# A change to a kernel

A Trainium2 kernel in raw Bass. Each change is traced through the code before it is run; then its result is given, and at the end why.

## The inputs

From the reference program:

~~~python
kernel_name = 'mk_macaron_d2_jaxref_r8_6a3c23'
~~~

The reference program's inputs, by name, type and shape:

~~~text
L0_attn_hidden_states: float32 [1, 1024, 512]
L0_attn_Wq: float32 [512, 4096]
L0_attn_bq: float32 [4096]
L0_attn_Wk: float32 [512, 4096]
L0_attn_bk: float32 [4096]
L0_attn_Wv: float32 [512, 4096]
L0_attn_bv: float32 [4096]
L0_attn_Wo: float32 [4096, 512]
L0_attn_bo: float32 [512]
L0_attn_gq: float32 [4096]
L0_attn_gk: float32 [4096]
L0_ffn_w12: float32 [1024, 512]
L0_ffn_b12: float32 [1024]
L0_ffn_w3: float32 [512, 512]
L0_ffn_b3: float32 [512]
L1_attn_Wq: float32 [4096, 512]
L1_attn_bq: float32 [4096]
L1_attn_Wk: float32 [1024, 512]
L1_attn_bk: float32 [1024]
L1_attn_Wv: float32 [1024, 512]
L1_attn_bv: float32 [1024]
L1_attn_Wo: float32 [512, 4096]
L1_attn_M: float32 [8, 128, 128]
L1_attn_z: float32 [8, 128]
L1_ffn_w_gate: float32 [1376, 512]
L1_ffn_w_up: float32 [1376, 512]
L1_ffn_w_down: float32 [512, 1376]
~~~

## The kernel

This version passes the check below. Parts that the changes do not touch are left out, as marked.

~~~python
from contextlib import ExitStack
import concourse.bass as bass
from concourse import mybir
F32 = mybir.dt.float32
F32R = mybir.dt.float32r
ALU = mybir.AluOpType
ACT = mybir.ActivationFunctionType
AX = mybir.AxisListType
P = 128
TOK = 1024
DM = 512
NT = TOK // P
KB = DM // P
HALF = 512
# ... lines 15 to 25 left out
NGROUPS = HEADS // GROUP
# ... lines 27 to 30 left out
QSCALE = 128.0
# ... lines 32 to 40 left out
def wait(eng, sem, value):
    if isinstance(value, int) and value <= 0:
        return
    eng.wait_ge(sem, value)
# ... lines 45 to 53 left out
        self.ln = LayerNormBuffers(nc, ctx)
# ... lines 55 to 108 left out
class Prefetch:
# ... lines 110 to 132 left out
    def high(self, act):
        act.wait_ge(self.s_in, 16)
        self.nc.scalar.activation(self.first.hi[:, :self.n], self.first.raw[:, :self.n], ACT.Copy)\
            .then_inc(self.s_hi, 1)
    def low(self, eng, engine):
        eng.wait_ge(self.s_hi, 1)
        engine.tensor_tensor(self.first.lo[:, :self.n], self.first.raw[:, :self.n],
                                     self.first.hi[:, :self.n], ALU.subtract).then_inc(self.s_lo, 1)
# ... lines 141 to 148 left out
class ValuePrefetch:
# ... lines 150 to 155 left out
    def high(self, act):
        act.wait_ge(self.s_in, 16)
        self.nc.scalar.activation(self.weights.hi[:], self.weights.raw[:], ACT.Copy).then_inc(self.s_hi, 1)
    def low(self, eng, engine):
        eng.wait_ge(self.s_hi, 1)
        engine.tensor_tensor(self.weights.lo[:], self.weights.raw[:], self.weights.hi[:], ALU.subtract)\
            .then_inc(self.s_lo, 1)
# ... lines 163 to 175 left out
class LayerNorm:
    STEPS = NT + 3
    def __init__(self, core, ctx, tag, banks, prefetch, ahead, ahead_at=NT, keep=None, sign=1.0):
        self.ahead_at, self.keep, self.sign = ahead_at, keep, sign
        self.prefetch, self.first_products = prefetch, ahead(core)
# ... lines 181 to 183 left out
        def sem(name):
            return core.semaphore(f"{tag}_ln_{name}")
# ... lines 186 to 189 left out
        self.s_centred = sem("centred")
    def _psum(self, t):
        return self.core.bank(self.banks[t % len(self.banks)]).rearrange("p (k n) -> p k n", k=KB)
    def vector_first(self, v, k):
        t = k - 1
        if 0 <= t < NT:
            v.wait_ge(self.s_sd, t + 1)
            self.nc.vector.reciprocal(self.r0[:, t:t + 1], self.sd[:, t:t + 1]).then_inc(self.s_r0, 1)
    def vector(self, v, k):
        self.moments(v, k)
        self.normalise(v, k)
    def moments(self, v, k):
        nc = self.nc
        if k < NT:
            nc.vector.bn_stats(out=self.stats[:, k, :], in_=self.core.x[:, k, :]).then_inc(self.s_stats, 1)
            v.wait_ge(self.s_stats, k + 1)
            nc.vector.bn_aggr(out=self.meanvar[:, k, :], in_=self.stats[:, k, :]).then_inc(self.s_aggr, 1)
    def normalise(self, v, k):
        nc = self.nc
        t = k - 2
        if 0 <= t < NT:
            v.wait_ge(self.s_rstd, t + 1)
            wait(v, self.s_T, t - 1)
            nc.vector.tensor_scalar(self.xn[:, t % 2, :], self.core.x[:, t, :], self.meanvar[:, t, 0:1],
                                    self.rstd[:, t:t + 1], ALU.subtract, ALU.mult).then_inc(self.s_xn, 1)
        for t in [k - 3] if k < NT else {NT + 1: [NT - 3], NT + 2: [NT - 2, NT - 1]}.get(k, []):
            if t >= 0:
                self.low(v, t)
    def low(self, v, t):
        v.wait_ge(self.s_hi, t + 1)
        self.nc.vector.tensor_tensor(self.lo[:, :, t * P:(t + 1) * P], self._psum(t),
                                     self.hi[:, :, t * P:(t + 1) * P], ALU.subtract).then_inc(self.s_lo, 1)
    def gpsimd(self, pool, k):
        self.variance(pool, k)
        self.newton(pool, k)
    def variance(self, pool, k):
        nc = self.nc
        if k < NT:
            pool.wait_ge(self.s_aggr, k + 1)
            nc.gpsimd.tensor_scalar(self.var[:, k:k + 1], self.meanvar[:, k, 1:2], LN_EPS, None, ALU.add)\
                .then_inc(self.s_var, 1)
    def newton(self, pool, k):
        nc = self.nc
        t = k - 1
        if 0 <= t < NT:
            c = slice(t, t + 1)
            pool.wait_ge(self.s_r0, t + 1)
            nc.gpsimd.tensor_tensor(self.corr[:, c], self.var[:, c], self.r0[:, c], ALU.mult).then_inc(self.s_corr, 1)
            pool.wait_ge(self.s_corr, 3 * t + 1)
            nc.gpsimd.tensor_tensor(self.corr[:, c], self.corr[:, c], self.r0[:, c], ALU.mult)\
                .then_inc(self.s_corr, 1)
            pool.wait_ge(self.s_corr, 3 * t + 2)
            nc.gpsimd.tensor_scalar(self.corr[:, c], self.corr[:, c], -0.5 * self.sign, 1.5 * self.sign,
                                    ALU.mult, ALU.add)\
                .then_inc(self.s_corr, 1)
            pool.wait_ge(self.s_corr, 3 * t + 3)
            nc.gpsimd.tensor_tensor(self.rstd[:, c], self.r0[:, c], self.corr[:, c], ALU.mult)\
                .then_inc(self.s_rstd, 1)
    def scalar(self, act, k):
        self.high(act, k)
        self.root(act, k)
# ... lines 251 to 258 left out
    def centred(self, act, t):
        act.wait_ge(self.s_aggr, t + 1)
        wait(act, self.s_T, t - 1)
        self.nc.scalar.activation(self.xn[:, t % 2, :], self.core.x[:, t, :], ACT.Identity, scale=-1.0,
                                  bias=self.meanvar[:, t, 0:1]).then_inc(self.s_centred, 1)
    def scaled(self, act, t, done=None, n=None):
        act.wait_ge(done or self.s_rstd, n or t + 1)
        act.wait_ge(self.s_centred, t + 1)
        self.nc.scalar.activation(self.xn[:, t % 2, :], self.xn[:, t % 2, :], ACT.Copy,
                                  scale=self.rstd[:, t:t + 1]).then_inc(self.s_xn, 1)
    def high(self, act, k):
        t = k - 3
        if 0 <= t < NT:
            act.wait_ge(self.s_T, t + 1)
            self.nc.scalar.activation(self.hi[:, :, t * P:(t + 1) * P], self._psum(t), ACT.Copy)\
                .then_inc(self.s_hi, 1)
    def root(self, act, k):
        if k < NT:
            act.wait_ge(self.s_var, k + 1)
            self.nc.scalar.activation(self.sd[:, k:k + 1], self.var[:, k:k + 1], ACT.Sqrt).then_inc(self.s_sd, 1)
# ... lines 279 to 287 left out
    def transposed(self, pe, t):
        pe.wait_ge(self.s_xn, t + 1)
        wait(pe, self.s_lo if self.keep is None else self.s_kept, t + 1 - len(self.banks))
        for b in range(KB):
            last = self.nc.tensor.transpose(self._psum(t)[:, b, :], self.xn[:, t % 2, b * P:(b + 1) * P],
                                            self.core.ident[:])
        last.then_inc(self.s_T, 1)
    def first_part(self, pe, j, k0, k1):
        self._ahead(pe, j, k0, k1)
    def _ahead(self, pe, j, k0, k1):
        if j < len(self.first_products):
            out, pairs = self.first_products[j]
            pe.wait_ge(self.s_lo, NT // NH)
            pe.wait_ge(self.prefetch.s_lo, 1)
# ... lines 302 to 327 left out
def setup_block(core, ins, following, ahead):
    nc, ln = core.nc, core.ln
    SIZE = NT // NH
    with ExitStack() as ctx:
# ... lines 332 to 335 left out
        s_xn, s_T, s_hi, s_lo = (core.semaphore(f"setup_{n}") for n in ("xn_done", "transposed", "hi_done", "lo_done"))
        prefetch = Prefetch(core, ctx, "setup", following)
# ... lines 338 to 344 left out
        def _(sp):
            for t in range(NT):
                sp.dma_start(core.x[:, t, :], ins["x"][t * P:(t + 1) * P, :]).then_inc(loaded[t], 16)
                if t == SIZE - 1:
                    prefetch.load_first(sp)
            prefetch.load_second(sp)
            prefetch.load_third(sp)
# ... lines 352 to 359 left out
        def _(v):
            def moments(t):
                v.wait_ge(loaded[t], 16)
                nc.vector.bn_stats(out=ln.stats[:, t, :], in_=core.x[:, t, :]).then_inc(s_stats, 1)
                v.wait_ge(s_stats, t + 1)
                nc.vector.bn_aggr(out=ln.meanvar[:, t, :], in_=ln.stats[:, t, :]).then_inc(s_aggr, 1)
            def variances(i):
                c = batch(i)
                v.wait_ge(s_aggr, SIZE * (i + 1))
                nc.vector.tensor_scalar(ln.var[:, c], ln.meanvar[:, c, 1], LN_EPS, None, ALU.add).then_inc(s_var, 1)
            def roots(i):
# ... lines 371 to 374 left out
                nc.vector.tensor_tensor(ln.corr[:, c], ln.var[:, c], ln.r0[:, c], ALU.mult).then_inc(s_corr, 1)
                v.wait_ge(s_corr, 2 * i + 1)
                nc.vector.scalar_tensor_tensor(out=ln.corr[:, c], in0=ln.corr[:, c], scalar=-0.5, in1=ln.r0[:, c],
                                               op0=ALU.mult, op1=ALU.mult).then_inc(s_corr, 1)
                v.wait_ge(s_corr, 2 * i + 2)
                nc.vector.scalar_tensor_tensor(out=ln.rstd[:, c], in0=ln.corr[:, c], scalar=1.5, in1=ln.r0[:, c],
                                               op0=ALU.add, op1=ALU.mult).then_inc(s_rstd, 1)
            def normalise(t):
                v.wait_ge(s_rstd, t // SIZE + 1)
                wait(v, s_T, t - 1)
                nc.vector.tensor_scalar(ln.xn[:, t % 2, :], core.x[:, t, :], ln.meanvar[:, t, 0:1],
                                        ln.rstd[:, t:t + 1], ALU.subtract, ALU.mult).then_inc(s_xn, 1)
            def low(t):
                v.wait_ge(s_hi, t + 1)
                nc.vector.tensor_tensor(ln.lo[:, :, t * P:(t + 1) * P], psum(t), ln.hi[:, :, t * P:(t + 1) * P],
                                        ALU.subtract).then_inc(s_lo, 1)
            for t in range(SIZE):
                moments(t)
# ... lines 393 to 396 left out
            prefetch.low(v, nc.vector)
            normalise(2)
            normalise(3)
            low(0)
            low(1)
            moments(4)
            low(2)
            low(3)
            for t in range(5, NT):
                moments(t)
# ... lines 407 to 411 left out
            low(4)
            normalise(7)
            for t in range(5, NT):
                low(t)
        @block.scalar
        def _(act):
            def root(i):
                c = batch(i)
                act.wait_ge(s_var, i + 1)
                nc.scalar.activation(ln.sd[:, c], ln.var[:, c], ACT.Sqrt).then_inc(s_sd, 1)
            def high(t):
                act.wait_ge(s_T, t + 1)
                nc.scalar.activation(ln.hi[:, :, t * P:(t + 1) * P], psum(t), ACT.Copy).then_inc(s_hi, 1)
            root(0)
            prefetch.high(act)
            for t in range(SIZE):
                high(t)
            root(1)
            for t in range(SIZE, NT):
                high(t)
        @block.tensor
        def _(pe):
            def transposed(t):
                pe.wait_ge(s_xn, t + 1)
                wait(pe, s_lo, t - 3)
                for b in range(KB):
                    last = nc.tensor.transpose(psum(t)[:, b, :], ln.xn[:, t % 2, b * P:(b + 1) * P], core.ident[:])
                last.then_inc(s_T, 1)
            def first(j):
                out, pairs = first_products[j]
                pe.wait_ge(s_lo, SIZE)
                pe.wait_ge(prefetch.s_lo, 1)
# ... lines 444 to 451 left out
def ffn0_block(core, ins, tag, following, ahead, weights=None):
    nc = core.nc
    x, xT = core.x, core.ln
    with ExitStack() as ctx:
        def sb(name, shape, dt=F32):
            return ctx.enter_context(nc.sbuf_tensor(f"{tag}_{name}", shape, dt))
        def sem(name):
            return core.semaphore(f"{tag}_{name}")
        prefetch = ValuePrefetch(core, tag, weights, following[0]) if weights else Prefetch(core, ctx, tag, following)
        ln = LayerNorm(core, ctx, tag, (6, 7), prefetch, ahead, keep=weights.xT if weights else None)
# ... lines 462 to 476 left out
        biased, down_done, added, left_in = sem("biased"), sem("down_done"), sem("added"), sem("left_in")
# ... lines 478 to 482 left out
        def _(sp):
# ... lines 484 to 489 left out
            if not prefetch.early:
                sp.wait_ge(up_done, NH * (MB0 - 1) - 1)
                sp.wait_ge(w_lo_done, MB0 - 1)
            prefetch.load(sp)
            if weights:
# ... lines 495 to 499 left out
                sp.wait_ge(prefetch.s_lo, 1)
# ... lines 501 to 504 left out
        def _(pool):
            pool.wait_ge(b3_in, 16)
            nc.gpsimd.tensor_tensor(b3[:], b3[:], core.half.broadcast_to([P, DM]), ALU.mult).then_inc(biased, 1)
            pool.wait_ge(biased, 1)
            for u, (mb, th) in enumerate(units):
                nc.gpsimd.tensor_tensor(x[:, u, :], x[:, u, :], b3[:], ALU.add).then_inc(biased, 1)
# ... lines 511 to 520 left out
        def _(v):
            for u, (mb, th) in enumerate(units):
# ... lines 523 to 529 left out
                if u == (len(units) - 2 if prefetch.early else len(units) - 1):
                    prefetch.low(v, nc.vector)
                v.wait_ge(sig_done, u + 1)
                nc.vector.scalar_tensor_tensor(out=gated[:, u % 2, :], in0=x1, scalar=b12[:, mb:mb + 1],
                                               in1=sig[:, u % 2, :], op0=ALU.add, op1=ALU.mult)\
# ... lines 535 to 537 left out
                nc.vector.scalar_tensor_tensor(out=h[:, u % 2, :], in0=x2, scalar=b12[:, MB0 + mb:MB0 + mb + 1],
                                               in1=gated[:, u % 2, :], op0=ALU.add, op1=ALU.mult)\
                    .then_inc(h_done, 1)
            for k in range(ln.STEPS):
                ln.vector_first(v, k)
                if k < NT:
                    v.wait_ge(down_done, k + 1)
                    v.wait_ge(biased, k + 2)
                    nc.vector.scalar_tensor_tensor(out=x[:, k, :], in0=core.bank(4 + k % 2), scalar=0.5,
                                                   in1=x[:, k, :], op0=ALU.mult, op1=ALU.add).then_inc(added, 1)
                    v.wait_ge(added, k + 1)
                ln.vector(v, k)
        @block.scalar
        def _(act):
# ... lines 552 to 560 left out
            for u, (mb, th) in enumerate(units):
# ... lines 562 to 565 left out
                if u == (len(units) - 3 if prefetch.early else len(units) - 1):
                    prefetch.high(act)
# ... lines 568 to 580 left out
        def _(pe):
# ... lines 582 to 599 left out
            for k in range(ln.STEPS):
                if k < NT:
                    pe.wait_ge(h_lo_done, NH * (MB0 - 1) + k * P // HALF + 1)
                    wait(pe, added, k - 1)
                    down(k, range(MB0 - 1 if k < 2 else 0, MB0)).then_inc(down_done, 1)
                ln.tensor(pe, k)
def qkv_block(core, ins, scratch, values):
    nc = core.nc
    with ExitStack() as ctx:
        def sb(name, shape, dt=F32):
            return ctx.enter_context(nc.sbuf_tensor(f"qkv_{name}", shape, dt))
        def sem(name):
            return core.semaphore(f"qkv_{name}")
        QUADS, UNITS, EARLY, WITHIN, BODY = 4, 8, 5, 1, 6
# ... lines 614 to 618 left out
        LAST = NGROUPS * QUADS
# ... lines 620 to 708 left out
        def _(sp):
# ... lines 710 to 736 left out
            def body(g):
# ... lines 738 to 765 left out
                if is_last(g):
# ... lines 767 to 769 left out
                    sp.wait_ge(p3_done, LAST)
# ... lines 771 to 783 left out
        def _(pool):
            def sums_of_weights(g, j, fourth):
# ... lines 786 to 795 left out
                nc.gpsimd.tensor_tensor(s[0], a21, a22, ALU.add).then_inc(s_made, 1)
# ... lines 797 to 799 left out
            def add_square(g, j, kind):
# ... lines 801 to 804 left out
                nc.gpsimd.tensor_tensor(part, part, sq[square(0, j, kind) % 4], ALU.add).then_inc(acc_done, 1)
            def add_output_bias(t):
                pool.wait_ge(bo_in, 16)
                nc.gpsimd.tensor_tensor(core.x[:, t, :], core.x[:, t, :], bo, ALU.add).then_inc(bo_added, 1)
# ... lines 809 to 839 left out
        def _(act):
# ... lines 841 to 859 left out
            def shared(g, j, kind):
                n, m = nth(g, j), square(g, j, kind)
                act.wait_ge(c_done[kind], g * QUADS + j + 1)
                if is_query(j):
                    wait(act, q_stored[kind], n * 32)
                    nc.scalar.activation(q_hi[kind][:], res[kind][:], ACT.Copy,
                                         scale=gain_now[:, head(j, kind):head(j, kind) + 1]).then_inc(q_hi_done, 1)
# ... lines 867 to 944 left out
            for t in range(AHEAD):
                c = slice(t, t + 1)
                act.wait_ge(bias_done, t + 1)
                nc.scalar.activation(core.acc[:, t, :], core.ps[t][:], ACT.Exp, bias=core.nbias[:, c],
                                     scale=core.rq[:, c], accum_out=core.sums[:, c])
        @block.vector
        def _(v):
            def low(g, j, done, n, a, b, src, k):
                hi, lo = left_hi[j % 2], left_lo[j % 2]
                v.wait_ge(done, (g * QUADS + j) * 2 + n)
                return nc.vector.tensor_tensor(lo[:, a * PART:b * PART].rearrange("p (k n) -> p k n", k=k), src,
                                               hi[:, a * PART:b * PART].rearrange("p (k n) -> p k n", k=k),
                                               ALU.subtract)
            def low_blocks(g, j):
                wait(v, p7_done, g * QUADS + j - 1)
                low(g, j, early_hi, 1, A11, S1, weights(g, j)[:, :, 0, :], KB).then_inc(blocks_lo, 1)
            def low_sums(g, j):
                low(g, j, early_hi, 2, S1, A22, s_raw[:, 0:3, :], 3).then_inc(early_lo, 1)
            def low_late(g, j):
                wait(v, p3_done, g * QUADS + j - 1)
                low(g, j, late_hi, 1, A22, S4, weights(g, j)[:, 2:4, 1, :], 2)
                low(g, j, late_hi, 2, S4, 7, s_raw[:, 3:4, :], 1).then_inc(late_lo, 1)
            def next_columns(g):
                nc.vector.tensor_copy(core.now, core.all_cols[:, :, bass.ds(g * GROUP, GROUP)]).then_inc(now_done, 1)
            def q_low(g, j, kind):
                if is_query(j):
                    v.wait_ge(q_hi_done, nth(g, j) * 4 + kind + 1)
                    nc.vector.scalar_tensor_tensor(out=q_lo[kind][:], in0=res[kind][:],
                                                   scalar=gain_now[:, head(j, kind):head(j, kind) + 1],
                                                   in1=q_hi[kind][:], op0=ALU.mult, op1=ALU.subtract)\
                        .then_inc(q_lo_done, 1)
            def evict(g, j, kind, bank, kept):
                res_free(v, g, j, kind)
                nc.vector.tensor_tensor(res[kind][:], bank, kept, ALU.add).then_inc(c_done[kind], 1)
# ... lines 979 to 993 left out
            def keep_u2(g, j):
# ... lines 995 to 997 left out
                nc.vector.tensor_scalar(u2[j % 2], e_bank(j), bias_now[j % 2][:, head(j, C12):head(j, C12) + 1], None,
                                        ALU.add).then_inc(u2_kept, 1)
# ... lines 1000 to 1003 left out
            def evict_values(g, u):
# ... lines 1005 to 1008 left out
                nc.vector.tensor_tensor(v_res[u % 2][:], values_bank(g, u), bv[:], ALU.add).then_inc(v_res_done, 1)
            def factors():
                v.wait_ge(sums_done, 1)
                nc.vector.tensor_scalar(ms, SUMS_BANK[:, 0:2 * NT].rearrange("p (a t) -> p a t", a=2),
                                        1.0 / INNER, RMS_EPS, ALU.mult, ALU.add).then_inc(ms_done, 1)
# ... lines 1014 to 1016 left out
                nc.vector.tensor_tensor(corr, ms, r0, ALU.mult).then_inc(rs_done, 1)
                v.wait_ge(rs_done, 2)
                nc.vector.tensor_tensor(corr, corr, r0, ALU.mult).then_inc(rs_done, 1)
                v.wait_ge(rs_done, 3)
                nc.vector.tensor_scalar(corr, corr, -0.5, 1.5, ALU.mult, ALU.add).then_inc(rs_done, 1)
                v.wait_ge(rs_done, 4)
                nc.vector.tensor_tensor(rs, r0, corr, ALU.mult).then_inc(rs_done, 1)
                v.wait_ge(rs_done, 5)
                nc.vector.tensor_scalar(core.rq, rs[:, 0, :], float(HD) ** -0.5, None,
                                        ALU.mult).then_inc(rms_done, 1)
                nc.vector.tensor_tensor(diag, core.ident[:].unsqueeze(1).broadcast_to([P, NT, P]),
                                        rs[:, 1, :].unsqueeze(2).broadcast_to([P, NT, P]), ALU.mult)\
                    .then_inc(diag_done, 1)
            def first_key():
# ... lines 1031 to 1035 left out
                nc.vector.tensor_tensor(core.kn, core.k_raw, core.rk[:], ALU.mult).then_inc(kn_done, 1)
# ... lines 1037 to 1039 left out
            def first_maxima():
                for t in range(AHEAD):
# ... lines 1042 to 1045 left out
                    nc.vector.tensor_scalar(core.nbias[:, c], core.maxes[:, c], core.rq[:, c], -1.0,
                                            ALU.mult, ALU.mult).then_inc(bias_done, 1)
# ... lines 1048 to 1054 left out
            nc.vector.tensor_tensor(gain, gain, core.cols["gk"], ALU.mult).then_inc(gain_done, 1)
# ... lines 1056 to 1127 left out
        def _(pe):
# ... lines 1129 to 1162 left out
            def sums():
                pe.wait_ge(acc_done, 2 + LAST * 4)
# ... lines 1165 to 1231 left out
def attention_block(core, ins, scratch, following, ahead):
# ... lines 1233 to 1239 left out
    with ExitStack() as ctx:
        def sb(name, shape, dt=F32):
            return ctx.enter_context(nc.sbuf_tensor(f"at_{name}", shape, dt))
        def sem(name):
            return core.semaphore(f"at_{name}")
# ... lines 1245 to 1267 left out
        s_wo, s_added = sem("wo_done"), sem("added")
        prefetch = Prefetch(core, ctx, "at", following)
        ln = LayerNorm(core, ctx, "at", (2, 3, 4, 5), prefetch, ahead, sign=-1.0)
# ... lines 1271 to 1303 left out
        def _(sp):
# ... lines 1305 to 1325 left out
            prefetch.load(sp)
        @block.gpsimd
        def _(pool):
# ... lines 1329 to 1331 left out
            def k_norm(h):
                pool.wait_ge(k_in, h * 16)
                wait(pool, k_hi, h - 1)
                nc.gpsimd.tensor_tensor(kn[:], k_raw[:], rk, ALU.mult).then_inc(kn_done, 1)
# ... lines 1336 to 1339 left out
            def step(i, l):
# ... lines 1341 to 1352 left out
                if last_heads(i) and l == 12:
                    prefetch.low(pool, nc.gpsimd)
                if final(i, l) is not None:
                    ln.newton(pool, final(i, l))
                    ln.variance(pool, final(i, l))
            steps(pool, step)
            ln.newton(pool, NT)
        @block.scalar
        def _(act):
# ... lines 1362 to 1369 left out
            def step(i, l):
# ... lines 1371 to 1387 left out
                if exists(i, l) and not made_ahead(i, l):
                    act.wait_ge(s_bias, p + 1)
                    wait(act, s_T, 2 * (p - 4) + 2)
                    nc.scalar.activation(probs[l % 4], scores(l)[:], ACT.Exp, bias=nbias[:, l % 4:l % 4 + 1],
                                         scale=rq[:, l % NT:l % NT + 1], accum_out=sums[:, l % 4:l % 4 + 1])\
# ... lines 1393 to 1406 left out
                if last_heads(i) and l == 12:
                    prefetch.high(act)
# ... lines 1409 to 1411 left out
            def last_head(k):
                if k == Y_AT:
                    ln.scaled(act, k - 2)
                    ln.root(act, k - 1)
                    ln.centred(act, k - 1)
                if k >= 2:
                    ln.high(act, k + 1)
                    ln.scaled(act, k - 1)
                ln.root(act, k)
                ln.centred(act, k)
            steps(act, step)
            nc.scalar.preload_act_table(ACT.Sigmoid)
            ln.high(act, NT + 1)
            ln.scaled(act, NT - 1)
            ln.high(act, NT + 2)
        @block.vector
        def _(v):
            def step(i, l):
# ... lines 1430 to 1435 left out
                if exists(i, l) and not made_ahead(i, l):
# ... lines 1437 to 1439 left out
                    nc.vector.tensor_scalar(nbias[:, l % 4:l % 4 + 1], maxes[:, l % 4:l % 4 + 1],
                                            rq[:, l % NT:l % NT + 1], -1.0, ALU.mult, ALU.mult)\
# ... lines 1442 to 1455 left out
                if exists(i, l, WO_LAG):
# ... lines 1457 to 1461 left out
                    nc.vector.scalar_tensor_tensor(out=x[:, tile, :], in0=core.bank(WO_BANK), scalar=rsums[:, c:c + 1],
                                                   in1=x[:, tile, :], op0=ALU.mult, op1=ALU.add)\
                        .then_inc(s_added, 1)
                    if final(i, l) is not None:
                        v.wait_ge(s_added, STEPS - NT + final(i, l) + 1)
                        ln.vector_first(v, final(i, l))
                        ln.moments(v, final(i, l))
                        if final(i, l) >= 2:
                            ln.low(v, final(i, l) - 2)
            steps(v, step)
            ln.vector_first(v, NT)
            for t in (NT - 2, NT - 1):
                ln.low(v, t)
        @block.tensor
        def _(pe):
            def step(i, l):
# ... lines 1478 to 1532 left out
                if k is not None and k >= 2:
                    pe.wait_ge(s_exp, STEPS)
                    ln.transposed(pe, k - 2)
                    if k >= NT - 2:
                        ln.first_part(pe, 0, 2 * (k - NT + 2), 2 * (k - NT + 3))
            steps(pe, step)
            ln.transposed(pe, NT - 2)
            ln.first_part(pe, 1, 0, KB)
            ln.transposed(pe, NT - 1)
class Truncation:
    def __init__(self, core, ctx, tag):
# ... lines 1544 to 1546 left out
        def sem(name):
            return core.semaphore(f"{tag}_{name}")
        self.clipped, self.mag, self.sign, self.near, self.over = (
            sb(n) for n in ("clipped", "magnitude", "sign", "nearest", "over"))
        self.s_clip, self.s_mag, self.s_sign, self.s_near, self.s_over, self.s_floor, self.s_out = (
            sem(n) for n in ("clip_done", "magnitude_done", "sign_done", "nearest_done", "over_done", "floor_done",
                             "trunc_done"))
    def clip(self, v, n):
        s = n % 2
        self.nc.vector.tensor_scalar(self.clipped[:, s, :], self.clipped[:, s, :], -QSCALE, QSCALE - 1,
                                     ALU.max, ALU.min).then_inc(self.s_clip, 1)
    def magnitude(self, act, n, scale=1.0):
        s = n % 2
        act.wait_ge(self.s_clip, n + 1)
        wait(act, self.s_out, n - 1)
        self.nc.scalar.activation(self.mag[:, s, :], self.clipped[:, s, :], ACT.Abs, scale=scale)\
            .then_inc(self.s_mag, 1)
        self.nc.scalar.activation(self.sign[:, s, :], self.clipped[:, s, :], ACT.Sign).then_inc(self.s_sign, 1)
    def nearest(self, v, n):
        s = n % 2
        v.wait_ge(self.s_mag, n + 1)
        wait(v, self.s_out, n - 1)
        self.nc.vector.tensor_scalar(self.near[:, s, :], self.mag[:, s, :], ROUND, ROUND, ALU.add, ALU.subtract)\
            .then_inc(self.s_near, 1)
        v.wait_ge(self.s_near, n + 1)
        self.nc.vector.tensor_tensor(self.over[:, s, :], self.near[:, s, :], self.mag[:, s, :], ALU.is_gt)\
            .then_inc(self.s_over, 1)
    def lower(self, engine, eng, n):
        s = n % 2
        eng.wait_ge(self.s_over, n + 1)
        engine.tensor_tensor(self.near[:, s, :], self.near[:, s, :], self.over[:, s, :], ALU.subtract)\
            .then_inc(self.s_floor, 1)
    def signed(self, engine, eng, n, out):
        s = n % 2
        eng.wait_ge(self.s_floor, n + 1)
        eng.wait_ge(self.s_sign, n + 1)
        engine.tensor_tensor(out, self.near[:, s, :], self.sign[:, s, :], ALU.mult).then_inc(self.s_out, 1)
def ffn1_block(core, ins, tag, following=None, ahead=None, out=None):
    nc = core.nc
    x, xT = core.x, core.ln
    with ExitStack() as ctx:
        def sb(name, shape, dt=F32):
            return ctx.enter_context(nc.sbuf_tensor(f"{tag}_{name}", shape, dt))
        def sem(name):
            return core.semaphore(f"{tag}_{name}")
        prefetch = Prefetch(core, ctx, tag, following) if out is None else None
        ln = LayerNorm(core, ctx, tag, (4, 5, 2, 3), prefetch, ahead, sign=-1.0) if out is None else None
        tr = Truncation(core, ctx, tag)
        w = [core.first, Chunk(nc, ctx, f"{tag}_w", raw=core.second_raw)]
        wd = [sb(f"wd{i}", [P, DM]) for i in range(2)]
        wd_hi, wd_lo = sb("wd_hi", [P, IB, DM], F32R), sb("wd_lo", [P, IB, DM], F32R)
        sig = sb("sig", [P, 2, HALF])
        silu = sb("silu", [P, 2, HALF])
        inter = sb("inter", [P, IB, TOK], F32R)
        q8 = sb("q8", [P, 2, HALF])
        w_in = [sem(f"w_in{i}") for i in range(2)]
        wd_in = [sem(f"wd_in{i}") for i in range(2)]
        w_hi_done, w_lo_done, wd_hi_done, wd_lo_done = (
            sem(n) for n in ("w_hi_done", "w_lo_done", "wd_hi_done", "wd_lo_done"))
# ... lines 1606 to 1613 stand in the diff
            return core.bank((FFN1_BANK + 2 * n) % 6 + part)
        LAST = NT - 1
        def down_bank(k):
            return core.bank(6 + k % 2)
        @block.sync
        def _(sp):
            for b in range(IB):
                if b >= 2:
                    wait(sp, w_lo_done, b - 2)
                    sp.dma_start(w[b % 2].raw[:], ins["wgu"][b]).then_inc(w_in[b % 2], 16)
                wait(sp, wd_lo_done, b - 1)
                sp.dma_start(wd[b % 2][:], ins["wdT"][b]).then_inc(wd_in[b % 2], 16)
            if out is None:
                sp.dma_start(core.ln.spare[:, 0:KVH], ins["bq1T"]).then_inc(bq_in, 16)
                sp.wait_ge(up_done, UP_UNITS - 1)
                sp.wait_ge(w_lo_done, IB - 1)
                prefetch.load(sp)
                sp.wait_ge(bq_in, 16)
            else:
                for t in range(NT):
                    sp.wait_ge(added, t + 1)
                    sp.dma_start(out[t * P:(t + 1) * P, :], x[:, t, :]).then_inc(stored, 16)
                sp.wait_ge(stored, 16 * NT)
        @block.gpsimd
        def _(pool):
            for b in range(IB):
                pool.wait_ge(wd_hi_done, b + 1)
                nc.gpsimd.tensor_tensor(wd_lo[:, b, :], wd[b % 2][:], wd_hi[:, b, :], ALU.subtract)\
                    .then_inc(wd_lo_done, 1)
# ... lines 1643 to 1656 stand in the diff
                wait(act, w_in[b % 2], 16 * (b // 2))
                wait(act, up_done, NH * (b - 1) - 1)
                nc.scalar.activation(w[b % 2].hi[:], w[b % 2].raw[:], ACT.Copy).then_inc(w_hi_done, 1)
            for n in range(UP_UNITS + 1):
                if n < UP_UNITS:
                    b, th = n // NH, n % NH
                    if th == 0:
                        if b + 1 < IB:
                            w_split(b + 1)
                        act.wait_ge(wd_in[b % 2], 16 * (b // 2 + 1))
                        nc.scalar.activation(wd_hi[:, b, :], wd[b % 2][:], ACT.Copy).then_inc(wd_hi_done, 1)
                    wait(act, up_done, n)
                    wait(act, silu_done, n - 1)
                    nc.scalar.activation(sig[:, n % 2, :], up_bank(n, 0), ACT.Sigmoid, scale=1.0 / QSCALE)\
                        .then_inc(sig_done, 1)
                if n >= 1:
                    tr.magnitude(act, n - 1)
            if out is None:
                prefetch.high(act)
            def magnitude(k):
                n = UP_UNITS + k
# ... lines 1678 to 1697 stand in the diff
                ln.high(act, LAST + 2)
                ln.scaled(act, LAST, last_rstd, 1)
                ln.high(act, LAST + 3)
                nc.scalar.preload_act_table(ACT.Exp)
        @block.vector
        def _(v):
            def w_split(b):
                v.wait_ge(w_hi_done, b)
                nc.vector.tensor_tensor(w[b % 2].lo[:], w[b % 2].raw[:], w[b % 2].hi[:], ALU.subtract)\
                    .then_inc(w_lo_done, 1)
            for n in range(UP_UNITS + 1):
                if n < UP_UNITS:
                    b, th = n // NH, n % NH
                    if th == 0 and b + 1 < IB:
                        w_split(b + 1)
                    v.wait_ge(sig_done, n + 1)
                    nc.vector.scalar_tensor_tensor(out=silu[:, n % 2, :], in0=up_bank(n, 0),
                                                   scalar=1.0 / QSCALE, in1=sig[:, n % 2, :],
                                                   op0=ALU.mult, op1=ALU.mult).then_inc(silu_done, 1)
                    v.wait_ge(silu_done, n + 1)
                    wait(v, tr.s_sign, n - 1)
                    nc.vector.tensor_tensor(tr.clipped[:, n % 2, :], up_bank(n, 1),
                                            silu[:, n % 2, :], ALU.mult).then_inc(prod_done, 1)
                    v.wait_ge(prod_done, n + 1)
# ... lines 1722 to 1736 stand in the diff
                nc.vector.tensor_scalar(near, mag, ROUND / 2, ROUND / 2, ALU.add, ALU.subtract).then_inc(tr.s_near, 1)
# ... lines 1738 to 1754 stand in the diff
            def last_factor():
# ... lines 1756 to 1762 stand in the diff
                v.wait_ge(last_corr, 1)
                nc.vector.scalar_tensor_tensor(out=ln.corr[:, c], in0=ln.corr[:, c], scalar=0.5, in1=ln.r0[:, c],
                                               op0=ALU.mult, op1=ALU.mult).then_inc(last_corr, 1)
# ... lines 1766 to 1791 stand in the diff
            for n in range(1, UP_UNITS):
                b, th = n // NH, n % NH
                s = slice(th * HALF, (th + 1) * HALF)
                wait(pe, w_lo_done, b)
                wait(pe, prod_done, n - 2)
                for part in range(2):
                    last = product(nc, up_bank(n, part), [
                        (w[b % 2].parts((part * KB + k) * P), (xT.hi[:, k, s], xT.lo[:, k, s]))
                        for k in range(KB)])
                last.then_inc(up_done, 1)
            def down(k, blocks):
                return product(nc, core.bank(6 + k % 2), [
                    ((inter[:, b, k * P:(k + 1) * P], None), (wd_hi[:, b, :], wd_lo[:, b, :])) for b in blocks],
                    start=blocks[0] == 0, stop=blocks[-1] == IB - 1)
            pe.wait_ge(wd_lo_done, IB - 1)
            pe.wait_ge(tr.s_out, NH * (IB - 2) + 1)
            for k in range(2):
                down(k, range(IB - 1))
            pe.wait_ge(wd_lo_done, IB)
            for k in range(NT):
                if k >= 2:
# ... lines 1813 to 1826 stand in the diff
    x, xT = core.x, core.ln
    with ExitStack() as ctx:
        def sb(name, shape, dt=F32):
            return ctx.enter_context(nc.sbuf_tensor(f"rt_{name}", shape, dt))
        def sem(name):
            return core.semaphore(f"rt_{name}")
        prefetch = Prefetch(core, ctx, "rt", following)
        ln = LayerNorm(core, ctx, "rt", (6, 7), prefetch, ahead)
        RING = 3
        TH = NT // NH
        raws = [core.first.raw, core.second_raw]
        w = [core.first, Chunk(nc, ctx, "rt_w1", whole(HEADW), raw=raws[1])]
        WO_RING = 3
        wo = [sb(f"wo{i}", [P, 2, DM]) for i in range(WO_RING)]
        wo_hi, wo_lo = sb("wo_hi", [P, KVH, DM], F32R), sb("wo_lo", [P, KVH, DM], F32R)
        sig, r = sb("sig", [P, 2, HALF]), sb("r", [P, 2, HALF])
        ret = sb("ret", [P, 2, TH, HD])
        sig_hi, sig_lo = sb("sig_hi", [P, 2, HALF], F32R), sb("sig_lo", [P, 2, HALF], F32R)
        ret_hi, ret_lo = sb("ret_hi", [P, KVH, TOK], F32R), sb("ret_lo", [P, KVH, TOK], F32R)
        bq = core.ln.spare[:, 0:KVH]
        bq_minus = core.ln.stats.rearrange("p t m -> p (t m)")[:, 0:KVH]
        den = rden = core.ln.spare[:, KVH:KVH + 2 * TH].rearrange("p (m t) -> p m t", m=2)
        w.append(Chunk(nc, ctx, "rt_w2", HEADW, raw=raws[0], pad=whole(HEADW)))
        w_in = [sem(f"w_in{i}") for i in range(2)]
        wo_in = [sem(f"wo_in{i}") for i in range(WO_RING)]
        w_hi_done, w_lo_done = sem("w_hi_done"), sem("w_lo_done")
        wo_pairs, wo_summed, wo_hi_done, wo_lo_done = (
            sem(n) for n in ("wo_pairs", "wo_summed", "wo_hi_done", "wo_lo_done"))
        q_done, neg_done, exp_done, er_done, sig_done, sig_hi_done, sig_lo_done, bq_minus_done = (
            sem(n) for n in ("q_done", "neg_done", "exp_done", "er_done", "sig_done", "sig_hi_done", "sig_lo_done",
                             "bq_minus_done"))
        nd_done, den_done, rden_done, ret_done, ret_T, ret_hi_done, ret_lo_done = (
            sem(n) for n in ("nd_done", "den_done", "rden_done", "ret_done", "ret_transposed", "ret_hi_done",
                             "ret_lo_done"))
        y_done, added = sem("y_done"), sem("added")
        block = core.open_block(ctx)
        UNITS = KVH * NH
        LAG = 2
        def tok(n):
            return slice(n % NH * HALF, (n % NH + 1) * HALF)
        def wo_sum(h):
            return wo[(2 * h + 1) % WO_RING][:, 0, :]
        def nd_bank(m, pair):
            return core.bank(2 + 2 * (m % 2) + pair).rearrange("p (t n) -> p t n", t=2)
        @block.sync
        def _(sp):
            for h in range(KVH):
                for p in (2 * h, 2 * h + 1):
                    wait(sp, wo_lo_done if (p - WO_RING) % 2 else wo_summed, (p - WO_RING) // 2 + 1)
                    sp.dma_start(wo[p % WO_RING][:], ins["wo1T"][h, p % 2 * 2:p % 2 * 2 + 2]
                                 .rearrange("g e n -> e g n")).then_inc(wo_in[p % WO_RING], 16)
                if h + 2 < KVH:
                    wait(sp, w_lo_done, h)
                    sp.dma_start(raws[h % 2][:, :HEADW], ins["heads"][h + 2]).then_inc(w_in[h % 2], 16)
            sp.wait_ge(nd_done, NH * (KVH - 1))
            sp.wait_ge(w_lo_done, KVH - 1)
            prefetch.load(sp)
        @block.gpsimd
        def _(pool):
# ... lines 1886 to 1891 left out
            for n in range(UNITS):
# ... lines 1893 to 1898 left out
                nc.gpsimd.tensor_tensor(two[:, 0, :], two[:, 0, :], two[:, 1, :], ALU.add).then_inc(wo_pairs, 1)
                if th == 1 and h + 2 < KVH:
                    w_low(h + 2)
            prefetch.low(pool, nc.gpsimd)
# ... lines 1903 to 1905 left out
        def _(act):
# ... lines 1907 to 1913 left out
            for n in range(UNITS + LAG + 1):
                if n < UNITS:
# ... lines 1916 to 1918 left out
                    nc.scalar.activation(sig[:, n % 2, :], core.bank(n % 2), ACT.Relu, scale=-1.0,
                                         bias=bq_minus[:, h:h + 1]).then_inc(neg_done, 1)
                    act.wait_ge(neg_done, n + 1)
                    nc.scalar.activation(sig[:, n % 2, :], sig[:, n % 2, :], ACT.Exp, scale=-1.0).then_inc(exp_done, 1)
# ... lines 1923 to 1940 left out
            prefetch.high(act)
# ... lines 1942 to 1944 left out
        def _(v):
            def sum_out(head):
                v.wait_ge(wo_pairs, NH * (head + 1))
                nc.vector.tensor_tensor(wo_sum(head), wo[2 * head % WO_RING][:, 0, :], wo_sum(head),
                                        ALU.add).then_inc(wo_summed, 1)
# ... lines 1950 to 1957 left out
            nc.vector.tensor_scalar(bq_minus, bq, -1.0, None, ALU.mult).then_inc(bq_minus_done, 1)
            for n in range(UNITS + LAG + 1):
# ... lines 1960 to 1964 left out
                if 0 <= m < UNITS:
# ... lines 1966 to 1973 left out
                    for pair in range(2):
                        two = slice(2 * pair, 2 * pair + 2)
                        nc.vector.tensor_tensor(ret[:, m % 2, two, :], nd_bank(m, pair)[:, :, 0:HD],
                                                rden[:, m % 2, two].unsqueeze(2).broadcast_to([P, 2, HD]), ALU.mult)\
                            .then_inc(ret_done, 1)
                if n < UNITS:
                    v.wait_ge(exp_done, n + 1)
                    v.wait_ge(er_done, n + 1)
                    nc.vector.tensor_tensor(sig[:, n % 2, :], sig[:, n % 2, :], r[:, n % 2, :], ALU.add)\
# ... lines 1983 to 1992 left out
            for k in range(ln.STEPS):
                ln.vector_first(v, k)
                if k < NT:
                    v.wait_ge(y_done, k + 1)
                    nc.vector.tensor_tensor(x[:, k, :], core.bank(k % 2), x[:, k, :], ALU.add)\
                        .then_inc(added, 1)
                    v.wait_ge(added, k + 1)
                ln.vector(v, k)
        @block.tensor
        def _(pe):
# ... lines 2003 to 2047 left out
            for k in range(ln.STEPS):
                if k < NT:
                    pe.wait_ge(ret_lo_done, UNITS - NH + k * P // HALF + 1)
                    wait(pe, added, k - 1)
# ... lines 2052 to 2118 left out
~~~

## The check

Each version is built for the chip and then run in the instruction-level simulator with its race detector on. The run must end, and the outputs must be finite and agree with the reference within bounds. A version can fail by a data race, a semaphore race, a deadlock, NaN or inf, wrong values, a read of memory that it has not written, or a refusal by the build. The simulator fills memory that was never written with NaN and refuses most reads of bytes that still belong to an earlier tile.

## Change 1, to the kernel above

~~~diff
--- before.py
+++ after.py
@@ -1606,8 +1606,8 @@
         up_done, sig_done, silu_done, prod_done = (
             sem(n) for n in ("up_done", "sig_done", "silu_done", "prod_done"))
         down_done, added, stored = sem("down_done"), sem("added"), sem("stored")
-        bq_in, limited, last_var, last_corr, last_rstd = (
-            sem(n) for n in ("bq_in", "limited", "last_var_done", "last_corr_done", "last_rstd_done"))
+        bq_in, last_var, last_corr, last_rstd = (
+            sem(n) for n in ("bq_in", "last_var_done", "last_corr_done", "last_rstd_done"))
         block = core.open_block(ctx)
         UP_UNITS = IB * NH
         def up_bank(n, part):
@@ -1643,14 +1643,9 @@
                 for th in range(NH):
                     tr.lower(nc.gpsimd, pool, NH * b + th)
                     tr.signed(nc.gpsimd, pool, NH * b + th, inter[:, b, th * HALF:(th + 1) * HALF])
-            for k in range(NT):
-                if k < LAST:
-                    tr.lower(nc.gpsimd, pool, UP_UNITS + k)
-                    wait(pool, limited, k - 1)
-                    tr.signed(nc.gpsimd, pool, UP_UNITS + k, q8[:, k % 2, :])
-                if ln and k >= 1:
-                    ln.variance(pool, k - 1)
-                    ln.newton(pool, k)
+            for t in range(LAST if ln else 0):
+                ln.variance(pool, t)
+                ln.newton(pool, t + 1)
         @block.scalar
         def _(act):
             def w_split(b):
@@ -1678,20 +1673,16 @@
                 act.wait_ge(down_done, k + 1)
                 wait(act, tr.s_out, n - 1)
                 nc.scalar.activation(tr.mag[:, n % 2, :], down_bank(k), ACT.Abs,
-                                     scale=QSCALE / 2 if k == LAST else QSCALE).then_inc(tr.s_mag, 1)
+                                     scale=QSCALE / 2).then_inc(tr.s_mag, 1)
                 nc.scalar.activation(tr.sign[:, n % 2, :], down_bank(k), ACT.Sign).then_inc(tr.s_sign, 1)
             for k in range(NT):
                 magnitude(k)
-                if ln:
-                    ln.high(act, k)
-                    if k >= 2:
-                        ln.scaled(act, k - 2)
-                    if k >= 1:
-                        ln.root(act, k - 1)
-                        ln.centred(act, k - 1)
+                if ln and k >= 1:
+                    ln.root(act, k - 1)
+                    ln.centred(act, k - 1)
+                    ln.high(act, k + 1)
+                    ln.scaled(act, k - 1)
             if ln:
-                ln.high(act, LAST + 1)
-                ln.scaled(act, LAST - 1)
                 act.wait_ge(last_var, 1)
                 nc.scalar.activation(ln.sd[:, LAST:NT], ln.var[:, LAST:NT], ACT.Sqrt).then_inc(ln.s_sd, 1)
                 ln.centred(act, LAST)
@@ -1722,15 +1713,8 @@
                     tr.clip(v, n)
                 if n >= 1:
                     tr.nearest(v, n - 1)
-            def add(t):
-                v.wait_ge(tr.s_out, UP_UNITS + t + 1)
-                nc.vector.tensor_scalar(tr.clipped[:, t % 2, :], q8[:, t % 2, :], -QSCALE, QSCALE - 1,
-                                        ALU.max, ALU.min).then_inc(limited, 1)
-                v.wait_ge(limited, t + 1)
-                nc.vector.scalar_tensor_tensor(out=x[:, t, :], in0=tr.clipped[:, t % 2, :], scalar=0.5, in1=x[:, t, :],
-                                               op0=ALU.mult, op1=ALU.add).then_inc(added, 1)
-            def last_tile():
-                n = UP_UNITS + LAST
+            def rounded(k):
+                n = UP_UNITS + k
                 mag, near, over, sign = (b[:, n % 2, :] for b in (tr.mag, tr.near, tr.over, tr.sign))
                 v.wait_ge(tr.s_mag, n + 1)
                 v.wait_ge(tr.s_out, n - 1)
@@ -1738,17 +1722,17 @@
                 v.wait_ge(tr.s_near, n + 1)
                 nc.vector.tensor_tensor(over, near, mag, ALU.is_gt).then_inc(tr.s_over, 1)
                 if ln:
-                    ln.vector_first(v, LAST)
+                    ln.vector_first(v, k)
                 v.wait_ge(tr.s_over, n + 1)
                 nc.vector.scalar_tensor_tensor(out=near, in0=over, scalar=-0.5, in1=near,
                                                op0=ALU.mult, op1=ALU.add).then_inc(tr.s_floor, 1)
                 v.wait_ge(tr.s_floor, n + 1)
                 v.wait_ge(tr.s_sign, n + 1)
-                nc.vector.scalar_tensor_tensor(out=q8[:, LAST % 2, :], in0=near, scalar=QSCALE / 2, in1=sign,
+                nc.vector.scalar_tensor_tensor(out=q8[:, k % 2, :], in0=near, scalar=QSCALE / 2, in1=sign,
                                                op0=ALU.min, op1=ALU.mult).then_inc(tr.s_out, 1)
                 v.wait_ge(tr.s_out, n + 1)
-                nc.vector.scalar_tensor_tensor(out=x[:, LAST, :], in0=q8[:, LAST % 2, :], scalar=(QSCALE - 1) / 2,
-                                               in1=x[:, LAST, :], op0=ALU.min, op1=ALU.add).then_inc(added, 1)
+                nc.vector.scalar_tensor_tensor(out=x[:, k, :], in0=q8[:, k % 2, :], scalar=(QSCALE - 1) / 2,
+                                               in1=x[:, k, :], op0=ALU.min, op1=ALU.add).then_inc(added, 1)
             def moments(t):
                 v.wait_ge(added, t + 1)
                 ln.moments(v, t)
@@ -1756,7 +1740,7 @@
                 c = slice(LAST, NT)
                 nc.vector.tensor_scalar(ln.var[:, c], ln.meanvar[:, c, 1], LN_EPS, None, ALU.add)\
                     .then_inc(last_var, 1)
-                ln.low(v, NT - 4)
+                ln.low(v, NT - 3)
                 ln.vector_first(v, NT)
                 v.wait_ge(ln.s_r0, NT)
                 nc.vector.tensor_tensor(ln.corr[:, c], ln.var[:, c], ln.r0[:, c], ALU.mult).then_inc(last_corr, 1)
@@ -1766,26 +1750,18 @@
                 v.wait_ge(last_corr, 2)
                 nc.vector.scalar_tensor_tensor(out=ln.rstd[:, c], in0=ln.corr[:, c], scalar=-1.5, in1=ln.r0[:, c],
                                                op0=ALU.add, op1=ALU.mult).then_inc(last_rstd, 1)
-            for k in range(LAST):
-                tr.nearest(v, UP_UNITS + k)
-                if ln and k == 0:
-                    prefetch.low(v, nc.vector)
-                if k >= 1:
-                    add(k - 1)
-                    if ln:
-                        moments(k - 1)
-                        if k >= 3:
-                            ln.low(v, k - 3)
-                        ln.vector_first(v, k)
-            add(LAST - 1)
+            for k in range(NT):
+                rounded(k)
+                if ln:
+                    moments(k)
+                    if k == 0:
+                        prefetch.low(v, nc.vector)
+                    if 2 <= k < LAST:
+                        ln.low(v, k - 2)
             if ln:
-                moments(LAST - 1)
-            last_tile()
-            if ln:
-                moments(LAST)
                 v.wait_ge(ln.s_aggr, NT)
                 last_factor()
-                for t in range(NT - 3, NT):
+                for t in range(NT - 2, NT):
                     ln.low(v, t)
         @block.tensor
         def _(pe):
@@ -1813,14 +1789,12 @@
                     pe.wait_ge(tr.s_sign, UP_UNITS + k - 1)
                 pe.wait_ge(tr.s_out, NH * (IB - 1) + k * P // HALF + 1)
                 down(k, range(IB - 1 if k < 2 else 0, IB)).then_inc(down_done, 1)
-                if ln and k >= 3:
-                    ln.transposed(pe, k - 3)
+                if ln and k >= 2:
+                    ln.transposed(pe, k - 2)
             if ln:
-                ln.first_part(pe, 0, 0, 1)
-                ln.transposed(pe, NT - 3)
-                ln.first_part(pe, 0, 1, 2)
+                ln.first_part(pe, 0, 0, KB // 2)
                 ln.transposed(pe, NT - 2)
-                ln.first_part(pe, 0, 2, KB)
+                ln.first_part(pe, 0, KB // 2, KB)
                 ln.transposed(pe, NT - 1)
 def retrieval_block(core, ins, following, ahead):
     nc = core.nc
~~~

### Trace

1. The diff in order.
   - Semaphore `limited` goes.
   - Pool: the final loop of `tr.lower`/`tr.signed` for units `UP_UNITS + k` goes. `variance(t)` and `newton(t + 1)` remain for t = 0..6.
   - Scalar: `magnitude` always scales by `QSCALE / 2`; `root`, `centred`, `high(k + 1)` and `scaled(k - 1)` are regrouped. The two tail calls go.
   - Vector: `add` goes, and `last_tile` becomes `rounded(k)` for every k. It touches `near`, `over`, `q8`, `x`, and increments `s_near`, `s_over`, `s_floor`, `s_out`, `added`.
   - Vector: `last_factor` does `low(NT - 3)`; the loop and tail of `low` are shifted.
   - PE: `transposed(k - 2)` replaces `k - 3`; `first_part` has two pieces instead of three.

2. `limited`: its only printed waits and increments were in the removed pool lines and `add`. No printed use is left.

3. Arithmetic of `rounded`. `mag` holds 64·|y|. Adding and subtracting `ROUND / 2` rounds to steps of 0.5, as the old last tile did, and `over` times -0.5 steps down. `min 64`, times sign, then `min 63.5`, plus x gives 0.5·clip(trunc, -128, 127). That agrees with the removed path's clip and scalar 0.5. All operands are SBUF fp32 on VectorE, so this is legal.

4. Could the layer norm schedule deadlock?
   - k=0: ACT does `magnitude(0)`. Vector does `rounded(0)` and `moments(0)`; then `prefetch.low` needs `prefetch.high`, issued before `magnitude(0)`.
   - k=1: ACT `root(0)` needs `s_var` 1, from `variance(0)` after `s_aggr` 1. Vector's `vector_first(1)` needs `s_sd` 1, pool's `newton(1)` needs `s_r0` 1, and ACT's `scaled(0)` needs `s_rstd` 1. `high(2)` has t=-1 and does nothing.
   - k=4: PE issues `down(4)`, then `transposed(2)` with `s_xn` 3, which `scaled(2)` gave in ACT trip 3. ACT `centred(3)` needs `s_T` 2, from PE trip 3. `high(5)` is t=2 and needs `s_T` 3, from PE trip 4. Vector `low(2)` needs `s_hi` 3.
   - k=7: ACT does `root(6)`, `centred(6)`, `high` of tile 5 and `scaled(6)`. The last needs `s_rstd` 7, and thus `vector_first(7)` inside `rounded(7)`, already released by `magnitude(7)`.

   No trip waits on a later one.

5. Tail. `last_factor` writes `var[:,7]`, then `low(5)` needs `s_hi` 6, given in ACT trip 7. `vector_first(NT)` needs `s_sd` 8, from the ACT root after `last_var`. The lows are tiles 0..4 in the loop, 5 in `last_factor`, then 6 and 7: each once, in count order. PE `transposed(6)` needs `s_xn` 7 and `s_lo` 3; `transposed(7)` needs `s_lo` 4. `xn` slots: `centred(t)` waits `s_T` t-1, so tile t-2 has been transposed. All close.

6. PE products ahead: `first_part(0, 0, 2)` and `(0, 2, 4)` cover the same KB = 4 pieces. The waits `s_lo` 4 and `prefetch.s_lo` 1 can be met before vector's tail. `_ahead`'s remaining lines and its bank choice are left out.

7. Semaphores `s_floor` and `s_out` change owner. For units 0..UP-1 (UP = `UP_UNITS`) pool increments both, through `lower` and `signed`. From unit UP on, vector now increments both. Before, the vector tile was UP+7 and followed `add(LAST - 1)`, which waited `s_out` UP+7. All pool increments were therefore finished before vector's first one. That wait went with `add`. Is there still an order between pool's unit UP-1 and `rounded(0)`?

8. `rounded(0)` has n = UP. It does `v.wait_ge(tr.s_mag, n + 1)` and `v.wait_ge(tr.s_out, n - 1)`, which is `s_out` ≥ UP-1. That covers pool's signed units 0..UP-2 only. `magnitude(0)` likewise waits `s_out` UP-1 and `down_done` 1. PE's `down(0)` waits `s_out` ≥ NH·(IB-1)+0+1 = UP-1 with NH = 2 (TOK/HALF), and `wd_lo_done` IB, which pool raises before its last units. None waits for `lower(UP-1)` or `signed(UP-1)`.

9. Vector's own chain in `rounded(0)`: `s_near` UP+1, `s_over` UP+1, both vector-only, then the `near` update increments `s_floor`. Pool meanwhile may be between `lower(UP-1)`, which would raise `s_floor` from UP-1 to UP, and `signed(UP-1)`, whose wait is `eng.wait_ge(self.s_floor, n + 1)`, i.e. UP. With pool's lower in flight and vector's increment landed, `s_floor` reads UP and pool's wait passes on the wrong increment. `signed(UP-1)` could then read `near` slot 1 before `lower` has written it. The Trainium skill (GPSIMD engine reference) says that an instruction's completion does not hold back the next Pool instruction, so pool's issue order gives no completion guarantee here.

10. Same question for `s_out`. Vector's `s_out` increment follows `s_floor` ≥ UP+1, so `lower(UP-1)` is finished, but `signed(UP-1)` may be pending. `magnitude(1)` waits `s_out` ≥ n-1 = UP. Pool's UP-1 plus vector's one meets it. ACT then writes `sign` slot (UP+1)%2 = 1, the slot that `signed(UP-1)` still reads. Vector's own wait for UP+1 needs both increments, so its side is sound. PE's wait at k=4 for UP follows `s_sign` of unit UP+2, hence `s_out` UP+1, and closes.

11. Can timing hide it? `rounded(0)` lies behind PE's `down(0)` and ACT's `magnitude(0)`, so pool probably finishes first in time and values would come out right. A detector working from order edges finds none: pool's `s_floor` wait at UP and ACT's `s_out` wait at UP can each be met by either engine's increment.

12. Forecast. No cycle, value, bank or coverage fault showed. The removed `add` waits leave two semaphores with increments from pool and vector unordered at the handover. The earliest is the `s_floor` increment in `rounded(0)` against pool's wait in `signed(UP-1)`. A semaphore race is expected first; the data race on `sign` or `near` is its consequence.

Verdict before the run: it fails with a semaphore race (chance of passing: 14 in 100).

### Result

The version failed with a semaphore race.

~~~text
SemaphoreRace: DVE (I-9243) increments semaphore 214:f1a_floor_done from 22 to 23 and is not ordered after Pool (I-8569)'s wait for it >= 22, which can be met by Pool (I-8567) (incremented it to 22) and also by this update: on hardware the wait may pass after either.
~~~

## Trying a fix

Steps 8 to 10 found this fault. DVE's 22-to-23 increment is the `s_floor` update in `rounded(0)`, Pool I-8569 is `signed(21)`, and I-8567 is `lower(21)`. Waiting for `s_out` 22 before that update orders both handovers; from k = 1 it already holds.

~~~diff
--- before.py
+++ after.py
@@ -1718,5 +1718,5 @@
                 mag, near, over, sign = (b[:, n % 2, :] for b in (tr.mag, tr.near, tr.over, tr.sign))
                 v.wait_ge(tr.s_mag, n + 1)
-                v.wait_ge(tr.s_out, n - 1)
+                v.wait_ge(tr.s_out, n)
                 nc.vector.tensor_scalar(near, mag, ROUND / 2, ROUND / 2, ALU.add, ALU.subtract).then_inc(tr.s_near, 1)
                 v.wait_ge(tr.s_near, n + 1)
~~~

`s_out` 22 follows `signed(21)` and thus its `s_floor` wait, so no vector increment can meet that wait. ACT's and PE's waits for `s_out` 22 are safe too, because increment 23 now follows the counted ones. No cycle arises: `signed(21)` needs only `nearest(21)` and `magnitude(21)`, both issued earlier. The remaining risk is a second fault hidden by the first, in the shifted layer norm or the left-out bank choice. Chance of passing: 88 in 100.

The patched version passed the check.

The pass confirms that ordering DVE's first `s_floor` increment after `signed(21)` cures the fault in the simulator; the patched version was not run on a chip. It gives up overlap of `rounded(0)`'s first operations with `signed(21)`; by the code, leaving that wait as it was and adding one for `s_out` 22 just before the `near` update would keep it. "`signed(21)` needs only `nearest(21)` and `magnitude(21)`" is false: its loop also has `pool.wait_ge(wd_hi_done, b + 1)`, raised earlier by ACT.

## Why change 1 failed

The deciding rule is in the message: a wait for a count "may pass after either" increment that can supply it. In the passing kernel, vector's first increment of `s_floor` and of `s_out` came after `add(LAST - 1)` had waited for `s_out` 29, which only Pool could then supply.

Chip: unclear (not run). In the failing version the mixed `s_out` count leaves ACT's write of `sign` slot 1 unordered with Pool's read; whether timing exposes it is not shown.

The trace in hindsight. Steps 7 to 9 decided it: the removed `add` waits, the handover wait that stops one count short, then Pool's own wait.

Step 9 goes too far in "could then read `near` slot 1 before `lower` has written it". `lower` and `signed` work on the same partitions of `near`, and by the Trainium skill's GPSIMD engine reference a core starts the next instruction after its own share, so it reads what it wrote itself. By that page, the data race on `near` that step 12 names falls with it on a chip; the one on `sign` stands.

Step 10's second race, on `s_out` in `magnitude(1)`, holds by the code but is not in the message. The patched version lacks it, since vector's first `s_out` increment now follows Pool's last.

Step 6 left the bank choice in `_ahead` to left-out lines; the patched version shows no fault there in the simulator.

To carry over. When work on a shared counting semaphore moves from one engine to another, check every wait on that count, on any engine, against the increments that it does not count: each must be ordered after the wait, or after the increments that the wait counted. Look first where a removed block carried the wait that gave this order.
